# A change to a kernel

A Trainium2 kernel in raw Bass. Each change is traced through the code before it is run; then its result is given, and at the end why.

## The inputs

From the reference program:

~~~python
kernel_name = 'mk_seq_postln_d2_jaxref_r8_73c77d'
~~~

The reference program's inputs, by name, type and shape:

~~~text
L0_attn_x: float32 [16, 256, 128]
L0_attn_w_qkv: float32 [128, 384]
L0_attn_w_out: float32 [128, 128]
L0_ffn_gate_w: float32 [128, 8]
L0_ffn_gate_b: float32 [8]
L0_ffn_w1: float32 [8, 128, 256]
L0_ffn_b1: float32 [8, 256]
L0_ffn_w2: float32 [8, 256, 128]
L0_ffn_b2: float32 [8, 128]
L1_attn_w_in: float32 [384, 128]
L1_attn_b_in: float32 [384]
L1_attn_w_out: float32 [128, 128]
L1_attn_b_out: float32 [128]
L1_ffn_gate_w: float32 [15, 128]
L1_ffn_fc1_w: float32 [15, 256, 128]
L1_ffn_fc1_b: float32 [15, 256]
L1_ffn_geglu_mult: float32 [15, 128]
L1_ffn_fc2_w: float32 [15, 128, 128]
L1_ffn_fc2_b: float32 [15, 128]
L1_ffn_s_fc1_w: float32 [512, 128]
L1_ffn_s_fc1_b: float32 [512]
L1_ffn_s_geglu_mult: float32 [256]
L1_ffn_s_fc2_w: float32 [128, 256]
L1_ffn_s_fc2_b: float32 [128]
~~~

## The kernel

This version passes the check below. Parts that the changes do not touch are left out, as marked.

~~~python
from contextlib import ExitStack
import concourse.bass as bass
from concourse import mybir
F32 = mybir.dt.float32
F32R = mybir.dt.float32r
BF16 = mybir.dt.bfloat16
U32 = mybir.dt.uint32
I32 = mybir.dt.int32
ALU = mybir.AluOpType
ACT = mybir.ActivationFunctionType
AX = mybir.AxisListType
NB = 16
T = 256
D = 128
NH = 16
HD = D // NH
NA = 2 * NB
SCALE = float(HD) ** -0.5
E0, E1 = 8, 15
EXPERTS = (E0, E1)
TOPK = (2, 3)
EPS = 1e-5
NEG = -2.0 ** 126
VW = HD + 1
DMA = 16
PAGE = 256
GROUPS = ((8, 8), (10, 6))
GROUP = []
# ... lines 29 to 33 left out
PAGES = [TOPK[L] * n * T // PAGE + EXPERTS[L] - 1 for L, _, n in GROUP]
FIRST_PAGE = [sum(PAGES[:g]) for g in range(len(GROUP))]
NPAGES = sum(PAGES)
F1_FROM = sum(PAGES[:len(GROUPS[0])])
CHUNK = [(g, j, min(2, PAGES[g] - j)) for g in range(len(GROUP)) for j in range(0, PAGES[g], 2)]
XS_PAGES = [max(PAGES[g] for g in range(len(GROUP)) if g % 2 == i) for i in range(2)]
FILL = 4
FILL_STEPS = [(i, j, min(j + FILL, hi)) for half in range(2) for i in range(2)
              for lo, hi in [((0, PAGES[i]), (PAGES[i], XS_PAGES[i]))[half]] for j in range(lo, hi, FILL)]
def group_of(q):
    for g, (L, b0, n) in enumerate(GROUP):
        if q // NB == L and b0 <= q % NB < b0 + n:
            return g
def page_group(n):
    g = 0
    while g + 1 < len(GROUP) and n >= FIRST_PAGE[g + 1]:
        g += 1
    return g
# ... lines 52 to 88 left out
RW, RX, RT, RH, RG, RY, RC = 4, 3, 3, 3, 2, 2, 2
RW1, RX1, RY1 = 7, 8, 4
X_PIECES = ((0, 2), (2, 4), (4, 8), (8, 16))
BANKS = ("S0", "S1", "T0", "T1", "O", "M", "N", "FH")
def h_bank(n):
    return "FH" if n < F1_FROM else ("FH", "S0", "T0", "O")[(n - F1_FROM) % 4]
def x_bank(n):
    return "M" if n < F1_FROM else ("M", "S1")[(n - F1_FROM) % 2]
def y_bank(n):
    return "N" if n < F1_FROM else ("N", "T1")[(n - F1_FROM) % 2]
def shared_bank(b, u):
# ... lines 100 to 149 stand in the diff
                add(e, "PE", S, 0.25, "scores_T", a, h, after=[("max_rows", a, u), ("weigh_V", a - (h < 8), (h // 4 - 2) % 4)],
                    bank=("T0", "T1")[h % 2])
                add(e + 0.4, "ACT", (0.51, 0.62)[L], 0.1, "exp", a, h, after=[("scores_T", a, h)], frees=("T0", "T1")[h % 2])
# ... lines 153 to 185 stand in the diff
        g, j, m = CHUNK[c]
        L = GROUP[g][0]
        pages = chunk_pages(c)
        rw, rx, ry = ((RW, RX, RY), (RW1, RX1, RY1))[L]
        C0 = (0, C1_FROM)[L]
        add(t - PRM["pre"][L], "SP", 0.48, PRM["l_x"][L], "x_load", c, after=[("scatter", q) for q in range(2 * NB) if group_of(q) == g]
            + [("page_T", n) for n in chunk_pages(c - rx)[-1:] if c >= C0 + rx] + ([("scores_T", NA - 2, 15)] if L else []))
        for i, n in enumerate(pages):
            add(t - PRM["pre_w"][L] + step * i, "SP", 1.12, PRM["l_w"][L], "w_load", n, after=[("table_row", g), ("page_keep", n - rw) if not L or n >= F1_FROM + rw else ()]
                + ([("build_w1",), ("scores_T", NA - 2, 7)] if L else []))
# ... lines 196 to 213 stand in the diff
            add(t + u + 1.0, "ACT", 0.49, 0.1, "shared_gelu", b, u,
                after=[("shared_fc1", b, u), ("shared_act", b - 2, u), ("weigh_V", NA - 1, 3)])
            add(t + u + 1.5, "DVE", 0.5, 0.1, "shared_act", b, u, after=[("shared_gelu", b, u), ("shared_fc2", b - 2)],
                frees=shared_bank(b, u))
        add(t + 3.2, "PE", 0.87, 0.25, "shared_fc2", b, after=[("shared_act", b, 0), ("shared_act", b, 1)], bank=shared_y_bank(b))
        add(t + 4.2, "DVE", 0.44, 0.1, "shared_add", b,
            after=[("shared_fc2", b)] + [("scatter", q) for q in range(2 * NB) if group_of(q) == group_of(NB + b)],
            frees=shared_y_bank(b))
    def group(g, t, due_pages, step, due_combine, gap):
        L, b0, n = GROUP[g]
        q0 = L * NB + b0
        add(t, "DVE", 2.2, 0.1, "table", g, after=[("route_rank", q0 + n - 1)])
        add(t + 2.5, "SP", 0.48, 2.4, "table_row", g, after=[("table", g)])
        for i in range(n):
            add(t + 2.5 + i, "POOL", 0.37, 0.1, "ypos_mul", q0 + i, after=[("table", g), ("ypos_add", q0 + i - 2)])
            add(t + 3 + i, "DVE", 0.5, 0.1, "ypos_add", q0 + i, after=[("ypos_mul", q0 + i), ("route_pos", q0 + i)])
            filled = [k for k, (j, lo, _) in enumerate(FILL_STEPS) if j == g % 2 and lo < PAGES[g]]
            read = [("page_T", FIRST_PAGE[g - 1] - 1)] if g >= 2 else []
            add(t + PRM["scat"][0] + PRM["scat"][1] * TOPK[L] * i, "POOL", 2.46 * TOPK[L], 2.5, "scatter", q0 + i,
                after=[("ypos_add", q0 + i), ("normalise", 0, q0 + i), ("clear_xs", filled[-1])] + read)
        first = [c for c, (k, _, _) in enumerate(CHUNK) if k == g]
        for i, c in enumerate(first):
            chunk(c, due_pages + 2 * step * i, step)
        for i in range(n):
            q = q0 + i
            add(due_combine + gap * i, "POOL", 2.46 * TOPK[L], 2.4, "gather", q,
                after=[("page_store", c) for c in first] + [("ypos_add", q), ("combine", q - RC)])
            add(due_combine + gap * i + 6.0, "DVE", (1.42, 2.12)[L], 0.1, "combine", q,
                after=[("gather", q), ("route_weight", q)] + ([("shared_add", q - NB)] if L else []))
            norm(1, q, due_combine + gap * i + 7.5, [("combine", q)])
            if L:
                add(due_combine + gap * i + 11.0, "SP", 0.44, 2.2, "store_out", q, after=[("normalise", 1, q)])
# ... lines 246 to 252 stand in the diff
    add(90.0, "DVE", 0.4, 0.1, "bias_add", after=[("bias_rows",)], frees="N")
# ... lines 254 to 272 stand in the diff
    turns = {}
    for key in sorted(steps):
        turns.setdefault(series(key), []).append(key)
    turns = {name: iter(keys) for name, keys in turns.items()}
    turn = {name: next(keys) for name, keys in turns.items()}
    left, next_steps = {}, {}
    for key, (_, _, _, _, after, _, _) in steps.items():
        need = [k for k in set(after) if k in steps]
        left[key] = len(need)
        for k in need:
            next_steps.setdefault(k, []).append(key)
    can_go = {on: {} for _, on, _, _, _, _, _ in steps.values()}
    for key, n in left.items():
        if n == 0:
            can_go[steps[key][1]][key] = 0.0
    engine_free = {on: 0.0 for on in can_go}
    bank_free = {k: 0.0 for k in BANKS}
    finish, order = {}, []
    while len(order) < len(steps):
        best = None
        for on, queue in can_go.items():
            begins = {}
            for key, ready in queue.items():
                bank = steps[key][5]
                if turn[series(key)] == key and (bank is None or bank_free[bank] is not None):
# ... lines 298 to 304 stand in the diff
        at, key = best
        _, on, busy, tail, _, bank, frees = steps[key]
        del can_go[on][key]
        turn[series(key)] = next(turns[series(key)], None)
        order.append((at, key))
        engine_free[on] = at + busy
        done = at + busy + tail
        if bank:
            bank_free[bank] = None
        if frees:
            bank_free[frees] = done
        finish[key] = done
        for k in next_steps.get(key, ()):
# ... lines 318 to 328 left out
        self.sem, self.per = sem, per
    def at(self, i, n):
        return i * self.per + n
    def all(self, i):
        return (i + 1) * self.per
def build(nc, x_in, xT_in, cols_in, rows_in, bmat_in, rmat_in, wqk_in, wvo_in, w0_in, w1_in, w2_in, b2_in, sw1_in, out):
    ctx = ExitStack()
    with ctx:
# ... lines 337 to 340 left out
        def signal(name, per=1):
            return Signal(ctx.enter_context(nc.semaphore(name)), per)
        X = sb("X", [D, 2 * NB, D])
        xG1 = sb("xG1", [D, NB, T])
        xG0 = sb("xG0", [D, 2, T])
        xT = sb("xT", [D, 2, T])
        parts = sb("parts", [D, 2, 2, T], F32R)
        QK = [sb(f"QK{i}", [D, NH // 2, 2, T], F32R) for i in range(4)]
        VPAD = NH * VW + 32 - VW
        V = [sb(f"V{i}", [D, 2, VPAD]) for i in range(3)]
        P = sb("P", [D, 2, 4, 2 * T])
# ... lines 352 to 359 left out
        mv = sb("mv", [D, 2, NA, 2, 2])
        rstd = sb("rstd", [D, 2, NA, 4, 2])
# ... lines 362 to 394 left out
        rows = sb("rows", [D, NROWS])
# ... lines 396 to 407 left out
        half = sb("half", [D, 2, 2])
# ... lines 409 to 422 left out
        bank = {n: ctx.enter_context(nc.psum_tensor(f"bank_{n}", [D, 2 * T], F32)) for n in BANKS}
# ... lines 424 to 439 left out
        rows_loaded = signal("rows_loaded")
        cleared = signal("cleared")
        cleared_dve = signal("cleared_dve")
# ... lines 443 to 470 left out
        o_norm = signal("o_norm", 2)
        onT_ps = signal("onT_ps")
        onT_kept = signal("onT_kept")
        proj_ps = signal("proj_ps")
# ... lines 475 to 480 stand in the diff
        gT_kept = signal("gT_kept")
        lg_ps = signal("lg_ps")
        lg_kept = signal("lg_kept")
        topped = signal("topped")
# ... lines 485 to 508 left out
        gathered = [[signal(f"gathered{L}{i}", 2 * TOPK[L] * DMA) for i in range(RC)] for L in range(2)]
        combined = [signal(f"combined{L}", 2 * TOPK[L]) for L in range(2)]
        sh_ps = signal("sh_ps", 2)
        sh_gelu = signal("sh_gelu", 2)
        sh_acted = signal("sh_acted", 2)
# ... lines 514 to 519 stand in the diff
                    eng.wait_ge(x_loaded[i].sem, DMA)
        def wait_xT(eng, a):
            if a < NB:
                eng.wait_ge(xT_loaded[a % 2].sem, xT_loaded[a % 2].all(a // 2))
            else:
                eng.wait_ge(xT_kept.sem, xT_kept.all(a - NB))
        def wait_stored(eng, g):
            L = GROUP[g][0]
            done = [y_slot(c) for c, (k, _, _) in enumerate(CHUNK) if k <= g]
            for i, stored in enumerate(y_stored[L]):
                eng.wait_ge(stored.sem, len([1 for ring, k, _ in done if (ring, k) == (L, i)]) * DMA)
        def xs_filled(g):
            lo, hi = (0, PAGES[g]) if g < 2 else (PAGES[g - 2], PAGES[g])
            return len([1 for i, a, _ in FILL_STEPS if i == g % 2 and lo <= a < hi])
# ... lines 534 to 538 left out
        def _(sp):
# ... lines 540 to 546 left out
            def load_xT(a):
# ... lines 548 to 550 left out
                sp.dma_start(xT[:, a % 2, :], xT_in[:, a, :]).then_inc(xT_loaded[a % 2].sem, DMA)
            def load_x(i):
                lo, hi = X_PIECES[i]
                sp.dma_start(X[:, 2 * lo:2 * hi, :], x_in[lo:hi].rearrange("b (c p) d -> p (b c) d", p=D))\
                    .then_inc(x_loaded[i].sem, DMA)
                if i == 0:
                    sp.dma_start(rows[:, :], rows_in.partition_broadcast(D)).then_inc(rows_loaded.sem, DMA)
# ... lines 558 to 565 left out
            def clear_xs(k):
                i, lo, hi = FILL_STEPS[k]
                if k == 0:
                    sp.wait_ge(fill_sem.sem, 1)
                dst = xs[i][lo * PAGE:hi * PAGE].rearrange("(p m) d -> p (m d)", p=D).rearrange("p (m c) -> p m c", c=T)
                sp.dma_start(dst, zeros[:, :].unsqueeze(1).broadcast_to((D, hi - lo, T))).then_inc(xs_clear[i if lo < PAGES[i] else i + 2].sem, DMA)
            def build_w1():
                sp.dma_start(wtab[:, :, 0:W_2[1]], w1_in).then_inc(tab_copied.sem, DMA)
                sp.wait_ge(mult_done.sem, 3)
                sp.dma_start(wtab[:, :, W_2[1]:W_2[1] + D].rearrange("e p c -> p e c"), w2m).then_inc(tab_copied.sem, DMA)
                sp.dma_start(wtab[:, :, W_B2[1]:W_B2[1] + D], b2[:, 0:1, :].broadcast_to((E1, D, D))).then_inc(tab_copied.sem, DMA)
            def stack(a, u):
# ... lines 578 to 586 stand in the diff
                for i, pair in enumerate((p[:, 0::2, :], p[:, 0::3, :], p[:, 1:3, :])):
                    sp.dma_start(QK[c % 4][HD * i:HD * i + HD, :, :, :].bitcast(F32), pair).then_inc(stacked[c % 4].sem, DMA)
            def table_row(g):
                sp.wait_ge(tabled.sem, tabled.all(g))
                sp.dma_start(tabrow[:, g, 0:PAGES[g]], tabi[0:PAGES[g], g:g + 1]).then_inc(tab_moved[g].sem, DMA)
            def w_load(n):
                g = page_group(n)
                L = GROUP[g][0]
                j = n - FIRST_PAGE[g]
# ... lines 596 to 603 left out
                elif L:
                    sp.wait_ge(st_ps.sem, st_ps.at(NA - 2, 8))
                sp.dma_start(w_of(n)[:, 0:WCOLS[L]], (w0_in, wtab)[L][bass.ds(e, 1)].rearrange("o p c -> (o p) c"))\
                    .then_inc(w_loaded[L][i].sem, DMA)
            def x_load(c):
                g, j, n = CHUNK[c]
                if j == 0:
                    sp.wait_ge(scattered[g].sem, GROUP[g][2] * 2 * TOPK[GROUP[g][0]] * DMA)
# ... lines 612 to 614 left out
                elif ring:
                    sp.wait_ge(st_ps.sem, st_ps.all(NA - 2))
                sp.dma_start(x_of(c)[:, 0:n, :, :], xs[g % 2][j * PAGE:(j + n) * PAGE].rearrange("(m p c) d -> p m c d", p=D, c=2))\
                    .then_inc(p_loaded[ring][i].sem, DMA)
            def page_store(c):
# ... lines 620 to 623 left out
            def store_out(q):
                b = q - NB
                sp.wait_ge(normed[1].sem, normed[1].all(q))
                sp.dma_start(out[b].rearrange("(c p) d -> p c d", p=D), X[:, 2 * b:2 * b + 2, :])\
                    .then_inc(out_stored.sem, DMA)
            run_plan({"load_first": load_first, "load_consts": load_consts, "load_xT": load_xT, "load_x": load_x, "load_later": load_later,
                      "clear_xs": clear_xs, "build_w1": build_w1, "stack": stack,
                      "table_row": table_row, "w_load": w_load, "x_load": x_load, "page_store": page_store,
# ... lines 632 to 634 left out
        def _(pool):
            pool.memset(zeros[:, :], 0.0).then_inc(fill_sem.sem, 1)
            pool.memset(half[:, 0, :], -0.5).then_inc(fill_sem.sem, 1)
            pool.memset(half[:, 1, :], EPS).then_inc(fill_sem.sem, 1)
            for i in range(3):
                pool.memset(V[i][:, :, :], 0.0).then_inc(fill_sem.sem, 1)
# ... lines 641 to 652 stand in the diff
            def residual_bias(a):
                t = X[:, 2 * (a - NB):2 * (a - NB) + 2, :]
                pool.wait_ge(bv_ready.sem, 3)
                pool.wait_ge(xT_ps.sem, xT_ps.all(a - NB))
                pool.tensor_tensor(t, t, rows[:, R_BO:R_BO + D].unsqueeze(1).broadcast_to((D, 2, D)), ALU.add)\
# ... lines 658 to 663 stand in the diff
                pool.wait_ge(powered[k].sem, powered[k].at(q, 1))
                pool.tensor_tensor(r[:, 1, :], r[:, 0, :], half[:, 0, :], ALU.pow).then_inc(powered[k].sem, 1)
                pool.wait_ge(powered[k].sem, powered[k].at(q, 3))
                pool.tensor_tensor(r[:, 3, :], r[:, 2, :], r[:, 1, :], ALU.mult).then_inc(powered[k].sem, 1)
            def route_diff(a):
# ... lines 669 to 674 left out
                pool.tensor_tensor(dm[L][:, b % 4, :, 0:n], lg[L][:, b % 4, :, :], top.broadcast_to((D, 2, n)), ALU.subtract)\
                    .then_inc(diffed.sem, 1)
                pool.tensor_tensor(dm[L][:, b % 4, :, n:n + k], m8[:, a % 4, :, 0:k], top.broadcast_to((D, 2, k)), ALU.subtract)\
                    .then_inc(diffed.sem, 1)
            def route_pos_mul(a):
# ... lines 680 to 697 left out
            def scatter(a):
                L, b = a // NB, a % NB
                g = group_of(a)
                if b == GROUP[g][1]:
                    pool.wait_ge(xs_clear[g].sem, xs_filled(g) * DMA)
                    if g >= 2:
                        pool.wait_ge(pT_ps.sem, pT_ps.all(FIRST_PAGE[g - 1] - 1))
                pool.wait_ge(yplaced.sem, yplaced.all(a))
                pool.wait_ge(normed[0].sem, normed[0].all(a))
                for blk in range(2):
                    for k in range(TOPK[L]):
                        pool.indirect_dma_start(xs[g % 2], bass.IndirectOffsetOnAxis(ypos[L][:, 2 * b + blk, k:k + 1], 0),
                                                X[:, 2 * b + blk, :], None).then_inc(scattered[g].sem, DMA)
# ... lines 711 to 729 left out
        def _(act):
            def x_T_keep(a):
# ... lines 732 to 734 left out
                act.activation(xT[:, a % 2, :], bank["M"][:, 0:T], ACT.Copy).then_inc(xT_kept.sem, 1)
            def qk_hi(a):
# ... lines 737 to 757 left out
            def max_keep(a, u):
# ... lines 759 to 762 left out
                act.activation(mrow[:, u, :], bank["M"][0:NH, 0:T], ACT.Copy).then_inc(m_kept.sem, 1)
            def max_rows(a, u):
# ... lines 765 to 775 left out
            def keep_O(a, g):
# ... lines 777 to 779 left out
                act.activation(OT[:, g, :], bank["O"][:, 0:T], ACT.Copy).then_inc(o_kept.sem, 1)
            def O_back_keep(a):
# ... lines 782 to 784 left out
                act.activation(OnT[:, :], bank["N"][:, 0:T], ACT.Copy).then_inc(onT_kept.sem, 1)
            def x_T2_keep(a):
# ... lines 787 to 791 left out
                o = xG0[:, a % 2, :] if a < NB else xG1[:, a - NB, :]
                act.activation(o, bank["N"][:, 0:T], ACT.Copy).then_inc(gT_kept.sem, 1)
            def route_exp(a):
                L, b = a // NB, a % NB
# ... lines 796 to 801 stand in the diff
                    act.activation(z, z, ACT.Identity, bias=rstd[:, k, q, 3, blk:blk + 1],
                                   scale=rstd[:, k, q, 1, blk:blk + 1]).then_inc(normed[k].sem, 1)
            def page_T_keep(n):
                act.wait_ge(pT_ps.sem, pT_ps.all(n))
# ... lines 806 to 808 left out
            def activate(n):
# ... lines 810 to 812 left out
                H, w = bank[h_bank(n)], w_of(n)
                if n >= RH:
                    act.wait_ge(y_ps.sem, y_ps.all(n - RH))
# ... lines 816 to 819 left out
            def gelu(n):
                m = n - F1_FROM
                act.wait_ge(h_ps.sem, h_ps.all(n))
                if m >= RG:
                    act.wait_ge(acted.sem, acted.all(n - RG))
                act.activation(gl[:, m % RG, :], bank[h_bank(n)][:, T:2 * T], ACT.Gelu,
                               bias=w_of(n)[:, W_B[1] + 1:W_B[1] + 2]).then_inc(gelued.sem, 1)
            def shared_gelu(b, u):
                act.wait_ge(sh_ps.sem, sh_ps.at(b, u + 1))
                if b < 2:
                    act.wait_ge(o_ps.sem, o_ps.all(NA - 1))
# ... lines 831 to 835 left out
            act.activation(warm[:, :], half[:, 0, 0:1], ACT.Exp).then_inc(warmed.sem, 1)
# ... lines 837 to 842 left out
        def _(pe):
            held = {}
            def free(k):
                if k in held:
                    sem, value = held[k]
                    pe.wait_ge(sem, value)
                return bank[k]
            def x_T(a):
                M = free("M")
                pe.wait_ge(normed[1].sem, normed[1].all(a - NB))
# ... lines 853 to 855 left out
                held["M"] = xT_kept.sem, xT_kept.all(a - NB)
            def qk(a):
                L = a // NB
                M = free("M")
# ... lines 860 to 867 left out
                held["M"] = lo_done.sem, lo_done.all(a)
            def v(a):
                L = a // NB
                M = free("M")
# ... lines 872 to 878 left out
                held["M"] = v_kept.sem, v_kept.all(a)
# ... lines 880 to 898 left out
            def max_T(a, u):
                M = free("M")
# ... lines 901 to 905 left out
                held["M"] = m_kept.sem, m_kept.at(a, u + 1)
            def scores_T(a, h):
# ... lines 908 to 923 left out
            def weigh_V(a, g):
                O = free("O")
# ... lines 926 to 938 left out
                held["O"] = o_kept.sem, o_kept.at(a, g + 1)
            def O_T(a, blk):
                N = free("N")
# ... lines 942 to 945 left out
                held["N"] = o_norm.sem, o_norm.at(a, blk + 1)
            def O_back(a):
                N = free("N")
# ... lines 949 to 952 left out
                held["N"] = onT_kept.sem, onT_kept.all(a)
            def proj(a):
                N = free("N")
# ... lines 956 to 960 left out
                held["N"] = summed.sem, summed.all(a)
            def x_T2(a):
                N = free("N")
                pe.wait_ge(normed[0].sem, normed[0].all(a))
# ... lines 965 to 967 left out
                held["N"] = gT_kept.sem, gT_kept.all(a)
            def logits(a):
                L, b = a // NB, a % NB
                N = free("N")
# ... lines 972 to 978 left out
                held["N"] = lg_kept.sem, lg_kept.all(a)
            def ranks(a):
                L = a // NB
                N = free("N")
# ... lines 983 to 991 left out
                held["N"] = ranked.sem, ranked.all(a)
# ... lines 993 to 1001 left out
            def fc1(n):
# ... lines 1003 to 1011 left out
            def fc2(n):
# ... lines 1013 to 1044 left out
            def bias_rows():
                N = free("N")
# ... lines 1047 to 1049 left out
                held["N"] = bv_ready.sem, 3
# ... lines 1051 to 1055 left out
        def _(dve):
# ... lines 1057 to 1059 left out
                dve.tensor_tensor(t, bank["N"][:, 0:D], t, ALU.add).then_inc(bv_ready.sem, 1)
            def prepare():
                dve.wait_ge(mult_in.sem, 4 * DMA)
                dve.wait_ge(rows_loaded.sem, DMA)
# ... lines 1064 to 1069 left out
            def qk_lo(a):
                dve.wait_ge(hi_done.sem, hi_done.all(a))
                M = bank["M"][:, :].rearrange("p (s t) -> p s t", s=2)
# ... lines 1073 to 1080 left out
            def row_max(a, h):
# ... lines 1082 to 1085 left out
                dve.tensor_reduce(mp[:, a % 2, 0:n, h], bank[("S0", "S1")[h % 2]][:, 0:n * w]
                                  .rearrange("p (a c) -> p a c", a=n), AX.X, ALU.max).then_inc(maxed.sem, 1)
            def max_neg(a, u):
                heads = slice(8 * u, 8 * u + 8)
# ... lines 1090 to 1097 left out
                dve.tensor_scalar(neg[:, u, :, 0, :], top, -1.0, None, ALU.mult).then_inc(m_hi.sem, 1)
                dve.wait_ge(m_hi.sem, m_hi.at(a, u + 1))
                dve.scalar_tensor_tensor(out=neg[:, u, :, 1, :], in0=top, scalar=-1.0, in1=neg[:, u, :, 0, :].bitcast(F32),
                                         op0=ALU.mult, op1=ALU.subtract).then_inc(m_lo.sem, 1)
            def O_norm(a, blk):
                dve.wait_ge(oT_ps.sem, oT_ps.at(a, blk + 1))
                O = bank["N"][:, :].rearrange("p (h w) -> p h w", w=32)
                if a >= 1:
                    dve.wait_ge(onT_ps.sem, onT_ps.all(a - 1))
                dve.reciprocal(oinv[:, blk, :], O[:, :, HD]).then_inc(o_inv.sem, 1)
# ... lines 1108 to 1111 left out
            def add_up(a):
# ... lines 1113 to 1118 left out
                t = X[:, 2 * b:2 * b + 2, :]
                dve.tensor_tensor(t, bank["N"][:, 0:T].rearrange("p (c d) -> p c d", c=2), t, ALU.add)\
                    .then_inc(summed.sem, 1)
            def stats(k, q):
# ... lines 1123 to 1127 left out
                    dve.wait_ge(combined[1].sem, combined[1].all(q - NB))
                if q >= 4:
                    dve.wait_ge(aggregated[k].sem, aggregated[k].all(q - 4))
                for blk in range(2):
                    dve.bn_stats(st6[:, k, q % 4, blk, :], X[:, 2 * (q % NB) + blk, :]).then_inc(statted[k].sem, 1)
# ... lines 1133 to 1138 stand in the diff
                src = bank["N"][:, 0:2 * n].rearrange("p (c e) -> p c e", c=2)
                dve.wait_ge(lg_ps.sem, lg_ps.all(a))
                if a >= 4:
                    dve.wait_ge(diffed.sem, diffed.all(a - 4))
                    dve.wait_ge(hot.sem, hot.all(a - 4))
                if L == 0:
                    dve.tensor_tensor(lg[0][:, b % 4, :, :], src, rows[:, R_GB:R_GB + E0].unsqueeze(1).broadcast_to((D, 2, E0)),
                                      ALU.add).then_inc(lg_kept.sem, 1)
                else:
                    dve.tensor_copy(lg[1][:, b % 4, :, :], src).then_inc(lg_kept.sem, 1)
# ... lines 1149 to 1154 left out
            def route_hot(a):
# ... lines 1156 to 1168 left out
            def route_rank(a):
# ... lines 1170 to 1172 left out
                N = bank["N"]
# ... lines 1174 to 1184 left out
            def route_weight(a):
# ... lines 1186 to 1190 left out
                dve.tensor_reduce(s[:, :, 0:1], e[:, :, 0:n].unsqueeze(2), AX.X, ALU.add).then_inc(sig.sem, 1)
                if L == 1:
                    dve.tensor_reduce(s[:, :, 1:2], e[:, :, n:n + k].unsqueeze(2), AX.X, ALU.add).then_inc(sig.sem, 1)
                    dve.wait_ge(sig.sem, sig.at(b, 2))
                    dve.scalar_tensor_tensor(out=s[:, :, 0], in0=s[:, :, 0], scalar=1e-20, in1=s[:, :, 1],
                                             op0=ALU.mult, op1=ALU.add).then_inc(sig.sem, 1)
# ... lines 1197 to 1199 left out
                dve.tensor_tensor(w, e[:, :, n:n + k], s[:, :, 1:2].broadcast_to((D, 2, k)), ALU.mult).then_inc(sig.sem, 1)
# ... lines 1201 to 1205 left out
            def ypos_add(q):
# ... lines 1207 to 1209 left out
                dve.tensor_reduce(o, eqs[L][:, q % 2, :, :, :], AX.X, ALU.add).then_inc(yplaced.sem, 1)
# ... lines 1211 to 1214 left out
            def table(g):
# ... lines 1216 to 1224 left out
                dve.tensor_reduce(nbk[:, g, 0:n], thr[:, 0:n, 0:nb], AX.X, ALU.add).then_inc(sig.sem, 1)
                dve.wait_ge(sig.sem, sig.at(g, 2))
                tri = cols[:, C_TRI:C_TRI + E1 * E1].rearrange("p (a b) -> p a b", a=E1)
                dve.tensor_tensor(cbt[:, 0:n, 0:n], tri[:, 0:n, 0:n], nbk[:, g, 0:n].unsqueeze(1).broadcast_to((D, n, n)),
                                  ALU.mult).then_inc(sig.sem, 1)
                dve.wait_ge(sig.sem, sig.at(g, 3))
                dve.tensor_reduce(cb[:, g, 0:n], cbt[:, 0:n, 0:n], AX.X, ALU.add).then_inc(sig.sem, 1)
                dve.wait_ge(sig.sem, sig.at(g, 4))
                dve.tensor_tensor(shift[:, g, 0, 0:n], cb[:, g, 0:n], nbk[:, g, 0:n], ALU.subtract).then_inc(sig.sem, 1)
                dve.wait_ge(sig.sem, sig.at(g, 5))
                dve.tensor_scalar(shift[:, g, 1, 0:n], shift[:, g, 0, 0:n], float(PAGE), None, ALU.mult).then_inc(sig.sem, 1)
                dve.tensor_scalar(gte[:, g, 0:n], cb[:, g, 0:n], cols[:, C_J:C_J + 1], None, ALU.is_le).then_inc(sig.sem, 1)
                dve.wait_ge(sig.sem, sig.at(g, 7))
                dve.tensor_reduce(ej[:, g, :], gte[:, g:g + 1, 0:n], AX.X, ALU.add).then_inc(sig.sem, 1)
                dve.wait_ge(sig.sem, sig.at(g, 8))
                dve.tensor_scalar(tabi[:, g:g + 1], ej[:, g, :], float(n - 1), None, ALU.min).then_inc(sig.sem, 1)
            def activate(n):
# ... lines 1242 to 1245 left out
                if n >= RH:
                    dve.wait_ge(y_ps.sem, y_ps.all(n - RH))
                dve.scalar_tensor_tensor(out=hT[:, n % RH, 0, :], in0=bank[h_bank(n)][:, 0:T],
                                         scalar=w_of(n)[:, W_B[1]:W_B[1] + 1], in1=gl[:, m % RG, :],
                                         op0=ALU.add, op1=ALU.mult).then_inc(acted.sem, 1)
            def page_keep(n):
# ... lines 1252 to 1257 left out
                elif ring and i == 0:
                    dve.wait_ge(o_ps.sem, o_ps.all(NA - 1))
# ... lines 1260 to 1262 left out
            def combine(q):
# ... lines 1264 to 1268 left out
                dve.wait_ge(normed[0].sem, normed[0].all(q))
                if L == 1:
                    dve.wait_ge(sh_added.sem, sh_added.all(b))
                for k in range(TOPK[L]):
                    for blk in range(2):
                        if k:
                            dve.wait_ge(sig.sem, sig.at(b, 2 * k - 1 + blk))
                        t = X[:, 2 * b + blk, :]
                        dve.scalar_tensor_tensor(out=t, in0=G[i][:, blk, k, :], scalar=wk[L][:, b, blk, k:k + 1], in1=t,
                                                 op0=ALU.mult, op1=ALU.add).then_inc(sig.sem, 1)
            def shared_act(b, u):
# ... lines 1280 to 1282 left out
                dve.scalar_tensor_tensor(out=P[:, b % 2, 1, u * T:(u + 1) * T], in0=bank[shared_bank(b, u)][:, 0:T],
                                         scalar=cols[:, C_SB + 2 * u:C_SB + 2 * u + 1], in1=P[:, b % 2, 0, u * T:(u + 1) * T],
                                         op0=ALU.add, op1=ALU.mult).then_inc(sh_acted.sem, 1)
            def shared_add(b):
                g = group_of(NB + b)
                dve.wait_ge(shy_ps.sem, shy_ps.all(b))
                dve.wait_ge(scattered[g].sem, GROUP[g][2] * 2 * TOPK[1] * DMA)
# ... lines 1290 to 1299 stand in the diff
def kernel(**inputs):
    import numpy as np
    import concourse.bacc as bacc
    import ml_dtypes
    from concourse.bass_utils import run_bass_kernel_spmd
    a = {k: np.asarray(v) for k, v in inputs.items()}
# ... lines 1306 to 1311 left out
    def attention_weights(w, w_out):
        qk = np.concatenate([w[:, 0:D][:, perm], w[:, D:2 * D][:, perm]], axis=1)
        return qk, np.concatenate([w[:, 2 * D:], w_out], axis=1)
# ... lines 1315 to 1323 left out
    mult = np.concatenate([a["L1_ffn_geglu_mult"], a["L1_ffn_s_geglu_mult"].reshape(2, D)], axis=0)
# ... lines 1325 to 1337 left out
    after = part[None, :] > part[:, None]
# ... lines 1339 to 1364 left out
~~~

## The check

Each version is built for the chip and then run in the instruction-level simulator with its race detector on. The run must end, and the outputs must be finite and agree with the reference within bounds. A version can fail by a data race, a semaphore race, a deadlock, NaN or inf, wrong values, a read of memory that it has not written, or a refusal by the build. The simulator fills memory that was never written with NaN and refuses most reads of bytes that still belong to an earlier tile. The race detector takes semaphore waits and drains, with what follows from them, as order. Queue order serves between TensorE's matmuls and transposes, except in the row-tile case below; on another engine it does not order a compute instruction's write after an earlier compute instruction's read, whatever the distance. It also counts as data races, when nothing orders them, two engines on one PSUM bank and 32-partition quadrant, reads included; two matmuls from different row tiles of one tiling mode into one bank and quadrant; and two Pool instructions in which different Q7 cores both read or both write the same 16 partitions, the cores being counted from each operand's start partition. A wait on an engine's compute instruction covers its earlier compute instructions. Most reads of SBUF or PSUM bytes last written under another tensor's name are refused, padding included.

## Change 1, to the kernel above

~~~diff
--- before.py
+++ after.py
@@ -100,50 +100,53 @@
     return ("FH", "S0", "T0", "O")[(2 * b + u) % 4]
 def shared_y_bank(b):
     return ("N", "T1")[b % 2]
-PRM = {"l_stack": 5.06, "l_max": (5.57, 6.14), "l_x": (4.85, 6.34), "l_w": (8.42, 5.14), "l_y": (4.15, 4.52),
-       "period": (21.0, 14.82), "first": 2.46, "lag_s": (4.5, 4.5), "step_s": (0.75, 0.75), "lag_t": (5.0, 6.12),
-       "step_t": (0.55, 0.99), "lag_o": (1.6, 1.96), "v": 1.23, "lag_r": 5.2, "pre": (9.66, 11.19),
-       "pre_w": (0.05, 7.9), "gap": 17.83, "f0": 32.99, "f0_step": 3.12, "f0_g": 3.84, "f0_gap": 5.52, "f1": 17.09,
-       "f1_step": 1.42, "f1_g": 2.21, "f1_gap": 2.68, "sh": 0.06, "sh_step": 24.61, "scat": (5.65, 2.32)}
+PRM = {"l_stack": 5.08, "l_max": (5.57, 6.14), "l_x": (4.8, 4.34), "l_w": (8.35, 3.1), "l_y": (4.22, 2.31), "period": (21.0, 14.82, 14.82),
+       "first": 2.6, "lag_s": (4.29, 4.78), "step_s": (0.75, 0.75), "lag_t": (5.08, 6.1), "step_t": (0.55, 1.02),
+       "lag_o": (1.42, 1.91), "v": 6.09, "lag_r": 5.24, "pre": (10.45, 18.99), "pre_w": (0.05, 9.93), "gap": 17.58,
+       "f0": (33.06, 33.06), "f0_step": (3.12, 3.12), "f0_g": (3.83, 3.83), "f0_gap": (7.27, 7.27), "f1": 18.21, "f1_step": (1.45, 1.45),
+       "f1_g": (3.5, 3.5), "f1_gap": (2.59, 2.59), "sh": (0.99, 300.0), "sh_step": (30.95, 30.95), "scat": (6.47, 2.4), "xT": 4.0,
+       "norm": (1.0, 2.2), "qk": (0.5, 1.5, 2.2), "max": (0.4, 0.8, 1.2), "wv": (0.5, 1.5), "pj": (1.0, 2.2, 0.8, 2.0),
+       "rt": (0.8, 1.2, 2.2, 2.2, 2.7, 3.2, 3.5), "pg": (0.5, 1.5, 2.5, 3.4), "wait": (0.02, 0.02, 0.02, 0.02, 0.02), "pe": 1.04}
 def plan():
     steps = {}
     def add(due, on, busy, tail, name, *x, after=(), bank=None, frees=None):
-        steps[(name,) + x] = (due, on, busy, tail, after, bank, frees)
+        steps[(name,) + x] = (due, on, busy * (PRM["pe"] if on == "PE" else 1.0), tail, after, bank, frees)
     P = PRM["period"]
     N0 = len(GROUPS[0])
     def norm(kind, q, t, after):
-        add(t, "DVE", 0.73, 0.1, "stats", kind, q, after=after)
-        add(t + 1.0, "POOL", 1.4, 0.1, "inverse_std", kind, q, after=[("stats", kind, q)])
-        add(t + 2.2, "ACT", 0.9, 0.1, "normalise", kind, q, after=[("inverse_std", kind, q)])
+        last = kind == 1 and q >= NB
+        add(t, "DVE", 0.85 if last else 0.73, 0.1, "stats", kind, q, after=after)
+        add(t + PRM["norm"][0], "POOL", 0.76 if last else 1.4, 0.1, "inverse_std", kind, q, after=[("stats", kind, q)])
+        add(t + PRM["norm"][1], "DVE" if last else "ACT", 0.5 if last else 0.9, 0.1, "normalise", kind, q, after=[("inverse_std", kind, q)])
     def attention(a, t):
         L, b = a // NB, a % NB
         S = (0.35, 0.245)[L]
         if L == 0:
-            add(t - 4.0, "SP", 0.45, 2.4, "load_xT", a, after=[("v", a - 2), ("qk", a - 2)])
+            add(t - PRM["xT"], "SP", 0.45, 2.4 if a < 2 else 4.0, "load_xT", a, after=[("v", a - 2), ("qk", a - 2)])
         else:
             add(t, "PE", 0.23, 0.25, "x_T", a, after=[("normalise", 1, b), ("v", a - 2), ("qk", a - 2)], bank="M")
             add(t, "ACT", 0.4, 0.1, "x_T_keep", a, after=[("x_T", a)], frees="M")
             add(t + 0.5, "POOL", 0.86, 0.1, "residual_bias", a, after=[("x_T", a), ("bias_add",)])
         x = [("load_xT", a), ("load_consts",)] if L == 0 else [("x_T_keep", a), ("load_later",)]
-        add(t + 0.5, "PE", 0.87, 0.25, "qk", a, after=x + [("stack", a - 1, 0), ("stack", a - 1, 1)], bank="M")
-        add(t + 1.5, "ACT", (0.64, 0.95)[L], 0.1, "qk_hi", a, after=[("qk", a)])
-        add(t + 2.2, "DVE", (0.72, 0.9)[L], 0.1, "qk_lo", a, after=[("qk_hi", a)], frees="M")
+        add(t + PRM["qk"][0], "PE", 0.87, 0.25, "qk", a, after=x + [("stack", a - 1, 0), ("stack", a - 1, 1)], bank="M")
+        add(t + PRM["qk"][1], "ACT", (0.64, 0.95)[L], 0.1, "qk_hi", a, after=[("qk", a)])
+        add(t + PRM["qk"][2], "DVE", (0.72, 0.9)[L], 0.1, "qk_lo", a, after=[("qk_hi", a)], frees="M")
         add(t + PRM["v"], "PE", 0.44, 0.25, "v", a, after=x + [("weigh_V", a - 3, 3)], bank="M")
         add(t + PRM["v"] + 0.6, "ACT", 0.4, 0.1, "v_keep", a, after=[("v", a)], frees="M")
         t += PRM["first"]
         for u in range(2):
             heads = range(8 * u, 8 * u + 8)
-            add(t, "SP", 2.03, PRM["l_stack"], "stack", a, u, after=[("qk_lo", a)] + [("scores_T", a - 2, h) for h in heads])
+            add(t, "SP", 2.03, PRM["l_stack"] if a else 7.0, "stack", a, u, after=[("qk_lo", a)] + [("scores_T", a - 2, h) for h in heads])
             t += PRM["lag_s"][L]
             for h in heads:
                 add(t, "PE", S, 0.25, "scores", a, h, after=[("stack", a, u), ("max_neg", a - 2, u)], bank=("S0", "S1")[h % 2])
                 add(t + 0.4, "DVE", (0.58, 0.71)[L], 0.1, "row_max", a, h, after=[("scores", a, h)],
                     frees=("S0", "S1")[h % 2])
                 t += PRM["step_s"][L]
-            add(t + 0.4, "DVE", (0.68, 0.6)[L], 0.1, "max_neg", a, u, after=[("row_max", a, h) for h in heads] + [("max_T", a - 1, u)])
-            add(t + 0.8, "PE", 0.25, 0.25, "max_T", a, u, after=[("max_neg", a, u), ("max_rows", a - 1, u)], bank="M")
-            add(t + 1.2, "ACT", 0.38, 0.1, "max_keep", a, u, after=[("max_T", a, u)], frees="M")
-            add(t + 1.2, "ACT", 0.66, PRM["l_max"][L], "max_rows", a, u, after=[("max_keep", a, u)])
+            add(t + PRM["max"][0], "DVE", (0.68, 0.6)[L], 0.1, "max_neg", a, u, after=[("row_max", a, h) for h in heads] + [("max_T", a - 1, u)])
+            add(t + PRM["max"][1], "PE", 0.25, 0.25, "max_T", a, u, after=[("max_neg", a, u), ("max_rows", a - 1, u)], bank="M")
+            add(t + PRM["max"][2], "ACT", 0.38, 0.1, "max_keep", a, u, after=[("max_T", a, u)], frees="M")
+            add(t + PRM["max"][2], "ACT", 0.66, PRM["l_max"][L] if a else 5.0, "max_rows", a, u, after=[("max_keep", a, u)])
             e = t + PRM["lag_t"][L]
             t -= PRM["lag_s"][L]
             for h in heads:
@@ -153,33 +156,33 @@
                 e += PRM["step_t"][L]
                 if h % 4 == 3:
                     g = h // 4
-                    add(e + 0.5, "PE", (0.95, 1.15)[L], 0.3, "weigh_V", a, g,
+                    add(e + PRM["wv"][0], "PE", (0.95, 1.15)[L], 0.3, "weigh_V", a, g,
                         after=[("exp", a, 4 * g + j) for j in range(4)] + [("v_keep", a), ("O_T", a - 1, 1)], bank="O")
-                    add(e + 1.5, "ACT", 0.4, 0.1, "keep_O", a, g, after=[("weigh_V", a, g)], frees="O")
+                    add(e + PRM["wv"][1], "ACT", 0.4, 0.1, "keep_O", a, g, after=[("weigh_V", a, g)], frees="O")
         t = e + PRM["lag_o"][L]
         for blk in range(2):
-            add(t + 1.0 * blk, "PE", 0.44, 0.25, "O_T", a, blk, after=[("keep_O", a, g) for g in range(4)] + [("O_back", a - 1)],
+            add(t + PRM["pj"][0] * blk, "PE", 0.44, 0.25, "O_T", a, blk, after=[("keep_O", a, g) for g in range(4)] + [("O_back", a - 1)],
                 bank="N")
-            add(t + 1.0 * blk + 0.5, "DVE", 0.62, 0.1, "O_norm", a, blk, after=[("O_T", a, blk)], frees="N")
-        t += 2.2
+            add(t + PRM["pj"][0] * blk + 0.5, "DVE", 0.62, 0.1, "O_norm", a, blk, after=[("O_T", a, blk)], frees="N")
+        t += PRM["pj"][1]
         add(t, "PE", 0.22, 0.25, "O_back", a, after=[("O_norm", a, 0), ("O_norm", a, 1), ("proj", a - 1)], bank="N")
         add(t + 0.3, "ACT", 0.4, 0.1, "O_back_keep", a, after=[("O_back", a)], frees="N")
-        add(t + 0.8, "PE", 0.44, 0.25, "proj", a, after=[("O_back_keep", a), ("residual_bias", a)] + [("load_x", i) for i, (lo, hi) in enumerate(X_PIECES) if lo <= a < hi],
+        add(t + PRM["pj"][2], "PE", 0.44, 0.25, "proj", a, after=[("O_back_keep", a), ("residual_bias", a)] + [("load_x", i) for i, (lo, hi) in enumerate(X_PIECES) if lo <= a < hi],
             bank="N")
         add(t + 1.5, "DVE", 0.44, 0.1, "sum", a, after=[("proj", a)], frees="N")
-        norm(0, a, t + 2.0, [("sum", a)])
+        norm(0, a, t + PRM["pj"][3], [("sum", a)])
         t += PRM["lag_r"]
         add(t, "PE", 0.22, 0.25, "x_T2", a, after=[("normalise", 0, a), ("logits", a - 2)], bank="N")
         add(t + 0.3, "ACT", 0.4, 0.1, "x_T2_keep", a, after=[("x_T2", a), ("build_w1",) if L else ()], frees="N")
-        add(t + 0.8, "PE", 0.42, 0.25, "logits", a, after=[("x_T2_keep", a), ("route_diff", a - 4), ("route_hot", a - 4)], bank="N")
-        add(t + 1.2, "DVE", 0.9, 0.1, "route_top", a, after=[("logits", a)], frees="N")
-        add(t + 2.2, "POOL", 0.42, 0.1, "route_diff", a, after=[("route_top", a), ("route_weight", a - 4)])
+        add(t + PRM["rt"][0], "PE", 0.42, 0.25, "logits", a, after=[("x_T2_keep", a), ("route_diff", a - 4), ("route_hot", a - 4)], bank="N")
+        add(t + PRM["rt"][1], "DVE", 0.9, 0.1, "route_top", a, after=[("logits", a)], frees="N")
+        add(t + PRM["rt"][2], "POOL", 0.42, 0.1, "route_diff", a, after=[("route_top", a), ("route_weight", a - 4)])
         add(t + 2.8, "ACT", 0.24, 0.1, "route_exp", a, after=[("route_diff", a)])
-        add(t + 2.2, "DVE", (0.44, 0.56)[L], 0.1, "route_hot", a, after=[("route_top", a), ("ranks", a - 4)])
-        add(t + 2.7, "PE", 0.4, 0.25, "ranks", a, after=[("route_hot", a), ("route_pos_mul", a - 4)], bank="N")
-        add(t + 3.2, "DVE", 0.3, 0.1, "route_rank", a, after=[("ranks", a), ("route_rank", a - 1)], frees="N")
+        add(t + PRM["rt"][3], "DVE", (0.44, 0.56)[L], 0.1, "route_hot", a, after=[("route_top", a), ("ranks", a - 4)])
+        add(t + PRM["rt"][4], "PE", 0.2, 0.25, "ranks", a, after=[("route_hot", a), ("route_pos_mul", a - 4)], bank="N")
+        add(t + PRM["rt"][5], "DVE", 0.3, 0.1, "route_rank", a, after=[("ranks", a), ("route_rank", a - 1)], frees="N")
         add(t + 3.6, "POOL", 0.28, 0.1, "route_pos_mul", a, after=[("route_rank", a), ("route_pos", a - 4)])
-        add(t + 3.5, "DVE", (0.6, 0.88)[L], 0.1, "route_weight", a, after=[("route_exp", a)])
+        add(t + PRM["rt"][6], "DVE", (0.6, 0.88)[L], 0.1, "route_weight", a, after=[("route_exp", a)])
         add(t + 4.2, "DVE", 0.26, 0.1, "route_pos", a, after=[("route_pos_mul", a)])
         return t + 4.0
     def chunk(c, t, step):
@@ -196,18 +199,18 @@
         for n in pages:
             add(t, "PE", 0.23, 0.25, "page_T", n, after=[("x_load", c), ("fc1", n - RT)], bank=x_bank(n))
             add(t, "ACT", 0.4, 0.1, "page_T_keep", n, after=[("page_T", n), ("fc1", n - RT)], frees=x_bank(n))
-            add(t + 0.5, "PE", 0.87, 0.25, "fc1", n, after=[("page_T_keep", n), ("w_load", n), ("fc2", n - RH), ("activate", n - RG),
+            add(t + PRM["pg"][0], "PE", 0.87, 0.25, "fc1", n, after=[("page_T_keep", n), ("w_load", n), ("fc2", n - RH), ("activate", n - RG),
                                                      ("weigh_V", NA - 1, 3) if L else ()], bank=h_bank(n))
             if L == 0:
-                add(t + 1.5, "ACT", 0.95, 0.1, "activate", n, after=[("fc1", n), ("fc2", n - RH)], frees=h_bank(n))
+                add(t + PRM["pg"][1], "ACT", 0.95, 0.1, "activate", n, after=[("fc1", n), ("fc2", n - RH)], frees=h_bank(n))
             else:
                 add(t + 1.5, "ACT", 0.49, 0.1, "gelu", n, after=[("fc1", n), ("activate", n - RG)])
                 add(t + 2.0, "DVE", 0.5, 0.1, "activate", n, after=[("gelu", n), ("fc2", n - RH)], frees=h_bank(n))
             stored = [("page_store", c - ry)] if c >= C0 + ry else [("weigh_V", NA - 1, 3)] if L else []
-            add(t + 2.5, "PE", (0.87, 0.44)[L], 0.25, "fc2", n, after=[("activate", n)] + stored, bank=y_bank(n))
-            add(t + 3.4, "DVE", 0.44, 0.1, "page_keep", n, after=[("fc2", n)] + stored, frees=y_bank(n))
+            add(t + PRM["pg"][2], "PE", (0.87, 0.44)[L], 0.25, "fc2", n, after=[("activate", n)] + stored, bank=y_bank(n))
+            add(t + PRM["pg"][3], "DVE", 0.44, 0.1, "page_keep", n, after=[("fc2", n)] + stored, frees=y_bank(n))
             t += step
-        add(t + 3.4, "SP", 0.45, PRM["l_y"][L], "page_store", c, after=[("page_keep", n) for n in pages])
+        add(t + PRM["pg"][3], "SP", 0.45, PRM["l_y"][L], "page_store", c, after=[("page_keep", n) for n in pages])
     def shared(b, t):
         for u in range(2):
             add(t + u, "PE", 0.87, 0.25, "shared_fc1", b, u, after=[("x_T2_keep", NB + b), ("shared_act", b - 2, u), ("weigh_V", NA - 1, 3)], bank=shared_bank(b, u))
@@ -246,7 +249,7 @@
     add(-9, "SP", 0.5, 2.4, "load_first")
     add(-7, "SP", 1.9, 2.8, "load_consts", after=[("load_xT", 0)])
     for i in range(len(X_PIECES)):
-        add(5 + 18 * i, "SP", 0.5, 2.4, "load_x", i, after=[("stack", 2 * i, 1)])
+        add(30 + 18 * i, "SP", 0.95 if i == 0 else 0.5, 6.0, "load_x", i, after=[("stack", max(1, 2 * i), 1)])
     add(60.0, "SP", 3.3, 3.0, "load_later", after=[("stack", 3, 0)])
     add(80.0, "DVE", 3.0, 0.1, "prepare", after=[("load_later",)])
     add(90.0, "PE", 0.3, 0.25, "bias_rows", after=[("prepare",)], bank="N")
@@ -254,19 +257,23 @@
     add(190.0, "SP", 1.6, 10.0, "build_w1", after=[("prepare",), ("stack", 8, 1)])
     for k in range(len(FILL_STEPS)):
         add(20 + 9.0 * k, "SP", 0.5, 3.5, "clear_xs", k, after=[("stack", 1 + k // 2, k % 2)])
-    starts = [P[0] * a if a < NB else P[0] * NB + PRM["gap"] + P[1] * (a - NB) for a in range(NA)]
+    starts = [P[0] * a if a < NB else P[0] * NB + PRM["gap"] + P[1] * min(a - NB, 8) + P[2] * max(a - NB - 8, 0) for a in range(NA)]
     routed = [attention(a, starts[a]) for a in range(NA)]
     for g in range(N0):
         t = routed[GROUP[g][1] + GROUP[g][2] - 1]
-        group(g, t, t + PRM["f0"], PRM["f0_step"], t + PRM["f0"] + PRM["f0_g"] + PRM["f0_step"] * PAGES[g], PRM["f0_gap"])
+        f0 = PRM["f0"][g], PRM["f0_step"][g]
+        group(g, t, t + f0[0], f0[1], t + f0[0] + PRM["f0_g"][g] + f0[1] * PAGES[g], PRM["f0_gap"][g])
     t = starts[NA - 1] + PRM["f1"]
     for g in range(N0, len(GROUP)):
         r = routed[NB + GROUP[g][1] + GROUP[g][2] - 1]
-        group(g, r, t, PRM["f1_step"], t + PRM["f1_step"] * PAGES[g] + PRM["f1_g"], PRM["f1_gap"])
-        t += PRM["f1_step"] * PAGES[g]
+        step, i = PRM["f1_step"][g - N0], g - N0
+        group(g, r, t, step, t + step * PAGES[g] + PRM["f1_g"][i], PRM["f1_gap"][i])
+        t += step * PAGES[g]
     for b in range(NB):
-        shared(b, starts[NA - 1] + PRM["f1"] + PRM["sh"] + PRM["sh_step"] * b)
+        i = page_group(FIRST_PAGE[group_of(NB + b)]) - N0
+        shared(b, starts[NA - 1] + PRM["f1"] + PRM["sh"][i] + PRM["sh_step"][i] * (b - GROUP[i + N0][1]))
     return lay_out(steps)
+ENGINES = ("PE", "DVE", "ACT", "POOL", "SP")
 def lay_out(steps):
     def series(key):
         return key[:2] if key[0] in ("stats", "inverse_std", "normalise") else key[:1]
@@ -298,7 +305,7 @@
                     begins[key] = max(ready, engine_free[on], bank_free[bank] if bank else 0.0)
             if begins:
                 first = min(begins.values())
-                due, key = min((steps[k][0], k) for k, at in begins.items() if at <= first + 0.02)
+                due, key = min((steps[k][0], k) for k, at in begins.items() if at <= first + PRM["wait"][ENGINES.index(on)])
                 if best is None or begins[key] < best[0]:
                     best = begins[key], key
         assert best, [k for k in steps if left[k] == 0 and k not in {o[1] for o in order}]
@@ -475,6 +482,7 @@
         summed = signal("summed")
         statted = [signal(f"statted{k}", 2) for k in range(2)]
         aggregated = [signal(f"aggregated{k}", 2) for k in range(2)]
+        var_ready = signal("var_ready")
         powered = [signal(f"powered{k}", 4) for k in range(2)]
         normed = [signal(f"normed{k}", 2) for k in range(2)]
         gT_ps = signal("gT_ps")
@@ -514,6 +522,8 @@
         shy_ps = signal("shy_ps")
         sh_added = signal("sh_added")
         out_stored = signal("out_stored")
+        def last_norm(k, q):
+            return k == 1 and q >= NB
         def wait_x(eng, b):
             for i, (lo, hi) in enumerate(X_PIECES):
                 if lo <= b < hi:
@@ -578,9 +588,9 @@
                 c = 2 * a + u
                 sp.wait_ge(lo_done.sem, lo_done.all(a))
                 if a < 2:
-                    sp.wait_ge(cleared.sem, (2, 4, 7, 10)[c])
-                    if c < 2:
-                        sp.wait_ge(cleared_dve.sem, c + 1)
+                    sp.wait_ge(cleared.sem, 1 + 3 * c)
+                    if c == 0:
+                        sp.wait_ge(cleared_dve.sem, 2)
                 else:
                     sp.wait_ge(st_ps.sem, st_ps.at(a - 2, 8 * u + 8))
                 p = parts[64 * u:64 * u + 64, :, :, :].bitcast(F32).rearrange("p s i t -> p (s i) t")
@@ -641,12 +651,11 @@
                 pool.wait_ge(fill_sem.sem, 3 + 2 * i + 1)
                 pool.memset(V[i][:, :, 0:NH * VW].rearrange("p c (h w) -> p c h w", w=VW)[:, :, :, HD:VW], 1.0)\
                     .then_inc(fill_sem.sem, 1)
-            clear = [(QK[0][96:128, :, 0, :], 0.0, 0), (QK[0][96:128, :, 1, :], 1.0, 0)]
-            clear += [(QK[1][96:128, :, 0, :], 0.0, 1), (QK[1][96:128, :, 1, :], 1.0, 1)]
-            for c in (2, 3):
-                clear += [(QK[c][0:96, :, :, :], 0.0, c), (QK[c][96:128, :, 0, :], 0.0, c), (QK[c][96:128, :, 1, :], 1.0, c)]
+            clear = [(QK[0][96:128, :, 1, :], 1.0)]
+            for c in (1, 2, 3):
+                clear += [(QK[c][96:128, :, 1, :], 1.0), (QK[c][:, :, 0, :], 0.0), (QK[c][0:96, :, 1, :], 0.0)]
             pool.wait_ge(fill_sem.sem, FILLS)
-            for k, (t, value, c) in enumerate(clear):
+            for k, (t, value) in enumerate(clear):
                 if k:
                     pool.wait_ge(cleared.sem, k)
                 pool.memset(t.bitcast(F32), value).then_inc(cleared.sem, 1)
@@ -658,6 +667,10 @@
                     .then_inc(bias_added.sem, 1)
             def inverse_std(k, q):
                 r = rstd[:, k, q, :, :]
+                if last_norm(k, q):
+                    pool.wait_ge(var_ready.sem, var_ready.all(q - NB))
+                    pool.tensor_tensor(r[:, 1, :], r[:, 0, :], half[:, 0, :], ALU.pow).then_inc(powered[k].sem, 4)
+                    return
                 pool.wait_ge(aggregated[k].sem, aggregated[k].all(q))
                 pool.tensor_tensor(r[:, 0, :], mv[:, k, q, :, 1], half[:, 1, :], ALU.add).then_inc(powered[k].sem, 1)
                 pool.tensor_scalar(r[:, 2, :], mv[:, k, q, :, 0], -1.0, None, ALU.mult).then_inc(powered[k].sem, 1)
@@ -796,6 +809,8 @@
                 act.wait_ge(diffed.sem, diffed.all(a))
                 act.activation(dm[L][:, b % 4, :, :], dm[L][:, b % 4, :, :], ACT.Exp).then_inc(gexped.sem, 1)
             def normalise(k, q):
+                if last_norm(k, q):
+                    return
                 act.wait_ge(powered[k].sem, powered[k].all(q))
                 for blk in range(2):
                     z = X[:, 2 * (q % NB) + blk, :]
@@ -1133,6 +1148,17 @@
                 for blk in range(2):
                     dve.wait_ge(statted[k].sem, statted[k].at(q, blk + 1))
                     dve.bn_aggr(mv[:, k, q, blk, :], st6[:, k, q % 4, blk, :]).then_inc(aggregated[k].sem, 1)
+                if last_norm(k, q):
+                    dve.wait_ge(aggregated[k].sem, aggregated[k].all(q))
+                    dve.tensor_scalar(rstd[:, k, q, 0, :], mv[:, k, q, :, 1], EPS, None, ALU.add).then_inc(var_ready.sem, 1)
+            def normalise(k, q):
+                if not last_norm(k, q):
+                    return
+                dve.wait_ge(powered[k].sem, powered[k].all(q))
+                for blk in range(2):
+                    z = X[:, 2 * (q % NB) + blk, :]
+                    dve.tensor_scalar(z, z, mv[:, k, q, blk, 0:1], rstd[:, k, q, 1, blk:blk + 1], ALU.subtract, ALU.mult)\
+                        .then_inc(normed[k].sem, 1)
             def route_top(a):
                 L, b = a // NB, a % NB
                 n = EXPERTS[L]
@@ -1290,10 +1316,10 @@
                 t = X[:, 2 * b:2 * b + 2, :]
                 dve.tensor_tensor(t, bank[shared_y_bank(b)][:, 0:T].rearrange("p (c d) -> p c d", c=2), t, ALU.add)\
                     .then_inc(sh_added.sem, 1)
-            for c in (0, 1):
-                dve.memset(QK[c][0:96, :, :, :].bitcast(F32), 0.0).then_inc(cleared_dve.sem, 1)
+            dve.memset(QK[0][:, :, 0, :].bitcast(F32), 0.0).then_inc(cleared_dve.sem, 1)
+            dve.memset(QK[0][0:96, :, 1, :].bitcast(F32), 0.0).then_inc(cleared_dve.sem, 1)
             run_plan({"qk_lo": qk_lo, "prepare": prepare, "bias_add": bias_add, "row_max": row_max, "max_neg": max_neg,
-                      "O_norm": O_norm, "sum": add_up, "stats": stats, "route_top": route_top, "route_hot": route_hot,
+                      "O_norm": O_norm, "sum": add_up, "stats": stats, "normalise": normalise, "route_top": route_top, "route_hot": route_hot,
                       "route_rank": route_rank, "route_weight": route_weight, "route_pos": route_pos, "ypos_add": ypos_add, "table": table,
                       "activate": activate, "page_keep": page_keep, "combine": combine, "shared_act": shared_act,
                       "shared_add": shared_add})
~~~

### Trace

1. The hunks, in order.
- `PRM`: new timing numbers. Scalars become tuples (`f0`, `f1_step`, `sh`, others), and new keys are `xT`, `norm`, `qk`, `max`, `wv`, `pj`, `rt`, `pg`, `wait`, `pe`.
- `add` scales PE busy time. `norm` puts `normalise` on DVE for kind 1, q >= 16. `attention` reads due times from `PRM`.
- `chunk`: due times from `PRM["pg"]`.
- Plan body: `load_x` due 30 and after `("stack", max(1, 2 * i), 1)`; `starts` with a third period; `group` and `shared` parameters per group; `ENGINES`.
- `lay_out`: a slack per engine.
- New semaphore `var_ready`; helper `last_norm`.
- `stack`: new waits on `cleared` and `cleared_dve`.
- Pool `clear` list: QK[0..3] memsets regrouped. DVE memsets: QK[0] only.
- `inverse_std`: short branch. ACT `normalise`: early return. DVE `stats`: extra op. DVE `normalise` and its entry in the plan table.

2. Do the `PRM` indices fit? `rt` has 7 entries and indices 0 to 6 are used; `pg` and `pj` have 4, with 0 to 3 used; `qk` and `max` have 3; `wv` and `norm` have 2. `f0` is indexed by g = 0, 1. `f1_step`, `f1_g` and `f1_gap` take 0 and 1. For `shared`, `page_group(FIRST_PAGE[group_of(NB + b)]) - N0` gives 0 for b = 0 to 9 and 1 for b = 10 to 15, and `GROUP[i + N0][1]` is then 0 or 10. `wait` has 5 entries and `ENGINES` has 5 names; `on` is the loop variable there. All are in range.

3. Can the new due times produce a deadlock? `lay_out` starts a step only once `left` has fallen to zero, its series turn has come and its bank is free. Due times choose only among startable steps, so each engine gets a subsequence of one order that keeps the listed dependencies. `v` moves from 1.23 to 6.09, yet `after=x + [("weigh_V", a - 3, 3)]` and the bank "M" rule remain. In PE code, `free("M")` follows program order through `held`, so a new neighbour in M still waits for the previous user. The late `sh` value 300.0 only lowers priority.
   The edge from `load_x(0)` to `stack(1, 1)`: that stack needs `qk_lo(1)`, which needs `qk(1)`, which needs `stack(0, 0)` and `stack(0, 1)`. None needs `proj(0)`, the consumer of `load_x(0)`. No cycle appears. `rows` arrives later, but `prepare` has `dve.wait_ge(rows_loaded.sem, DMA)`. For `route_top(0)`, whichever line waits for the rows DMA is not printed; a moved issue time does not alter a semaphore wait. `run_plan` itself is left out.

4. The QK clearing counts. Pool list: item 1 is QK[0][96:128,:,1,:]; items 2 to 4 are QK[1], 5 to 7 are QK[2], 8 to 10 are QK[3]. `sp.wait_ge(cleared.sem, 1 + 3 * c)` gives 1, 4, 7, 10. Each is the last item of that buffer, and `pool.wait_ge(cleared.sem, k)` makes item k + 1 follow item k.
   Coverage of QK[c], c >= 1: plane 0 on all 128 partitions, plane 1 on 0:96 as 0.0 and on 96:128 as 1.0. These are disjoint and complete, as before. For QK[0], DVE writes plane 0 everywhere and plane 1 on 0:96, and Pool writes plane 1 on 96:128. The DVE and Pool regions do not meet.

5. Can a stack DMA run ahead of a DVE clear? At c = 0 SP waits for `cleared_dve` at 2, the total of the two memsets. At c = 1 no DVE wait is needed, because QK[1] is now Pool's alone. Stacks are one series, so c runs 0, 1, 2, 3. The DMA rows 0 to 23 overwrite cleared bytes only after those waits, and `stacked` carries the order onward. The two DVE memsets have no wait between them, but they write disjoint bytes and have no SBUF inputs. This closes.

6. The last norm on DVE, q = 16 first. `stats(1, 16)` waits `aggregated[1].all(16)`, 34, so both `bn_aggr` results have landed. It then writes `rstd[:, 1, 16, 0, :]`, [128, 2], from `mv[:, 1, 16, :, 1]`, also [128, 2], and raises `var_ready` to 1. Pool waits `var_ready.all(0)`, 1, and reads `r[:, 0, :]` and `half[:, 0, :]`, which its own earlier wait on `FILLS` covers. It writes `r[:, 1, :]` and adds 4. At q = 31 the value needed is 16. Each q has its own `rstd` slice, so no slot is reused.

7. `powered[1]`: per = 4. q = 0 to 15 add 1 four times, giving 64; q = 16 adds 4, giving 68, and DVE waits `powered.all(16)` = 68. At q = 31 it is 128. Is a step of 4 allowed on a compute instruction? The Trainium skill's overview page says that compute semaphores increment by 1, in contrast with DMA's 16. It describes no build refusal for another amount, and a semaphore adds whatever the update carries. This remains a small doubt about the builder. The waits at `at(q, 1)` and `at(q, 3)` occur only for q < 16, before any increment of 4 in Pool's program.

8. `normed[1]` now has two incrementing engines. ACT gives 32 over q = 0 to 15, DVE 33 to 64. Could PE's `x_T(31)`, waiting for 32, be met by ACT's 30 plus two from DVE? `combine(16)` waits `sh_added.all(0)`, which follows `shared_fc2(0)`, `shared_act` and `shared_gelu(0, u)`. The last has `act.wait_ge(o_ps.sem, o_ps.all(NA - 1))`. `o_ps` at NA - 1 needs `weigh_V(31, 3)`, which PE issues after `x_T(31)` and its wait for 32. So DVE's first increment is ordered behind that wait, and hence behind all of ACT's increments. `store_out(16)` then waits 34, which only both DVE operations complete. The race suspicion closes on that `o_ps` wait.

9. Are both `normalise` functions called safely? ACT returns for q >= 16 and DVE returns for q < 16, so whether the plan runner filters by name or by engine, each q is done once. DVE order is `stats`, then `normalise`; Pool's step lies between them in dependency order, so DVE does not wait on work queued behind itself.

10. The DVE operation: `tensor_scalar(z, z, mean, rstd, subtract, mult)`. Both pointer scalars are [128, 1] fp32, meeting the Trainium skill's same-dtype rule. It computes (x − mean)·rstd, which equals the old x·rstd + (−mean·rstd). Input and output coincide exactly, so the overlap warning for 2-port modes, which concerns partial overlap, does not bite.
    Write after read on X: the `bn_stats` reads ended before `aggregated`, since `bn_aggr` waits `statted`. Read after write: `combine` is covered by `dve.wait_ge(combined[1].sem, ...)` in `stats`. `mv` was waited for in `stats` and `rstd` through `powered`. The outgoing DMA waits `normed`. For kind 1, q >= 16, slots 2 and 3 of `rstd` are no longer written; their only printed reader, slot 3 in ACT `normalise`, returns early.

11. Space: one extra semaphore and no new tensor. The total number of semaphores cannot be formed from the printed lines.

12. Weighing. No certain fault was found. The riskiest new access is DVE's increment of `normed[1]` beside ACT's, closed by `o_ps.all(NA - 1)` in `shared_gelu` on the way to `sh_added`. Next is the in-place DVE write of X, closed by `statted`, `aggregated` and `powered`. What remains is the increment of 4 and hidden waits that a reordered plan might violate as a deadlock. The forecast is a pass.

Verdict before the run: it passes the check (chance of passing: 82 in 100).

### Result

The version failed with a data race.

~~~text
RaceCondition: Single-core race (core 0)
READ(rows) without proper synchronization with prior op WRITE(rows) that updates rows_loaded to 16, but this READ only waited on rows_loaded >= 0. The prior op is SDMA packets on HWDGE queue of SP (qSPDynamicHW) engines 0,1,2,3,4,5,6,7,8,9,10,11,12,13,14,15 (#24 on engine 0).
Prior Instruction I-90 :  SP DMACopy out=[dt.float32@rows_set:[[136, 128], [1, 136]]] in=[dt.float32@rows_in_set:[[0, 128], [1, 136]]] queue=qSPDynamicHW mode=Copy oob_is_err=True cce_op=AluOpType.bypass single_packet=False ant_dge_precooked=True  update:S[rows_loaded]+=16
Current Instruction I-16530 : DVE TensorTensor wait:S[lg_ps]>=1 out=[dt.float32@lg0_set:[[64, 128], [1, 16]]] in=[dt.float32@bank_N_set:[[512, 128], [1, 16]], dt.float32@rows_set:[[136, 128], [0, 2], [1, 8]]] op=AluOpType.add  update:S[lg_kept]++1
~~~

## Trying a fix

The message names the read in `route_top(0)`: the DVE add of `bank_N` and `rows` into `lg0`, whose shown wait is `lg_ps` >= 1. The write is the `rows` DMA of `load_x(0)`, which raises `rows_loaded` to 16. The only printed DVE wait for it is in `prepare`, due at 80.0 and after `load_later`, too late for this read. The change moved `load_x(0)` from due 5 after `stack(0, 1)` to due 30 after `stack(1, 1)`. Likely a later stack's completion had ordered `rows` before; now it does not. The plan's edge through `proj(0)` orders only the places of the steps in the plan. A repair must supply the landing of `rows` before that add. A wait at the first reader cures this whatever the plan. `residual_bias` already has it through `bv_ready`.

~~~diff
--- before.py
+++ after.py
@@ -1164,4 +1164,6 @@
                 n = EXPERTS[L]
                 src = bank["N"][:, 0:2 * n].rearrange("p (c e) -> p c e", c=2)
+                if a == 0:
+                    dve.wait_ge(rows_loaded.sem, DMA)
                 dve.wait_ge(lg_ps.sem, lg_ps.all(a))
                 if a >= 4:
~~~

`rows_loaded` has one printed DMA of 16, so the wait asks for its full count, and later DVE reads follow it. No deadlock is expected: `load_x(0)` precedes `proj(0)`, `logits(0)` and `route_top(0)` in the plan and has no printed wait of its own. No count or space changes. The remaining risk is a second access that leaned on the old early load, in a left-out line, or an unrelated fault of the large change that this race hid. Chance of passing: 82 in 100.

The patched version passed the check.

The run confirms that the missing `rows_loaded` wait was the whole fault for the check; the patched version was not run on a chip. The patch cures it: one full-count wait before the first read, with the new place of `load_x(0)` kept. It gives up only the freedom of `route_top(0)` to start before `rows` lands. What protected the read before the change stays a guess at left-out lines. A stack's completion is a weak guess: each of its DMAs writes 8 partitions, so it may use only 8 of the 16 engines that carried `rows`, and its full count would then say nothing of the other 8. No other printed place needs mending.

## Why change 1 failed

The rule for a DMA that SP issues, as here, is that its data counts as landed only at the full count of its own completion semaphore, or behind a wait that is itself ordered after that landing. The Trainium skill's DMA page says that no count below the full one tells which bytes have landed, and this read waited for no count at all, so a chip could read stale rows too (not run). Before the change nothing printed in `route_top` protected the add: DVE had, likely, already met waits that stem from one or more later SP transfers that together used all the engines of the `rows` DMA; the printed lines do not show which. A wait on the X piece would not serve, since the rows DMA is issued after it.

The trace in hindsight. Step 3 went wrong. It wrote: "For `route_top(0)`, whichever line waits for the rows DMA is not printed; a moved issue time does not alter a semaphore wait." It assumed that such a wait existed. Yet `route_top` is printed from its head through the add: a wait on `lg_ps`, then on `diffed` and `hot` for `a >= 4`, then the read. With no explicit wait, only order that followed from the issue position could protect the read, and step 3 dismissed exactly that. It had noted that `rows` arrives later, but did not look for a wait ahead of this reader. Step 12 therefore ranked the wrong risks. The increment of 4 doubted in step 7 is still in the patched version, which built and passed.

To carry over. When a change delays a DMA step, list every transfer that step issues and find, for each reader, a wait before its first read on that transfer's own semaphore, or on a signal that is ordered after such a wait, as `bv_ready` is for `residual_bias`. A reader with neither was protected, if at all, by the old issue order, and that order must be traced again.
